# A change to a kernel

A Trainium2 kernel in raw Bass. Each change is traced through the code before it is run; then its result is given, and at the end why.

## The inputs

From the reference program:

~~~python
kernel_name = 'mk_lm_tower_d1_tok_ids512_r4_daef56'
~~~

The reference program's inputs, by name, type and shape:

~~~text
x: int32 [16, 256]
fside_BS_position: float32 [16, 256]
L0_tok_embeddings: float32 [3072, 128]
L0_tok_centers: float32 [3072]
L0_tok_log_variances: float32 [3072]
L0_attn_W_DQ: float32 [128, 64]
L0_attn_W_UQ: float32 [64, 256]
L0_attn_W_QR: float32 [64, 256]
L0_attn_W_DKV: float32 [128, 128]
L0_attn_W_UK: float32 [128, 64]
L0_attn_W_UV: float32 [128, 128]
L0_attn_W_KR: float32 [128, 64]
L0_attn_W_VR: float32 [128, 512]
L0_attn_W_O: float32 [512, 128]
L0_attn_q_ln_w: float32 [64]
L0_attn_kv_ln_w: float32 [128]
L0_attn_q_head_norm_w: float32 [64]
L0_attn_k_head_norm_w: float32 [64]
L0_ffn_w1: float32 [64, 128, 256]
L0_ffn_b1: float32 [64, 256]
L0_ffn_w2: float32 [64, 256, 128]
L0_ffn_b2: float32 [64, 128]
L0_ffn_router_w: float32 [128, 64]
L0_ffn_router_b: float32 [64]
~~~

## The kernel

This version passes the check below. Parts that the changes do not touch are left out, as marked.

~~~python
from contextlib import ExitStack
from dataclasses import dataclass
import numpy as np
import concourse.bass as bass
from concourse import mybir
F32 = mybir.dt.float32
F32R = mybir.dt.float32r
I32 = mybir.dt.int32
ACT = mybir.ActivationFunctionType
ALU = mybir.AluOpType
AX = mybir.AxisListType
P = 128
BATCH, SEQ, DIM = 16, 256, 128
TOKENS = BATCH * SEQ
TILES = TOKENS // P
# ... lines 16 to 28 left out
GT = 512
GROUPS = 4
SWEEP_TOKENS = GROUPS * GT
SWEEPS = TOKENS // SWEEP_TOKENS
# ... lines 33 to 39 stand in the diff
BLOCKS = 24
SLOTS = 256
# ... lines 42 to 52 left out
def after(eng, sem, value):
    if not isinstance(value, int) or value > 0:
        eng.wait_ge(sem, value)
def hold(eng, sem, value):
    eng.wait_ge(sem, value)
    if not isinstance(value, int):
# ... lines 59 to 72 left out
def repeat(eng, step, n, body=2):
    for t in range(body):
        step(t, t)
    with eng.Fori(1, n // body) as i:
        for b in range(body):
            step(i * body + b, b)
def in_range(t, n):
    return not isinstance(t, int) or 0 <= t < n
def lm_tower(nc, tok, pos, emb, centers, logvar, w_dq, w_uq, w_qr, w_dkv, w_uk, w_uv, w_kr, w_vr, w_o,
# ... lines 82 to 85 left out
    with ExitStack() as whole:
# ... lines 87 to 91 left out
        ident = keep("ident", [P, P])
        ones_row = keep("ones_row", [1, P])
        mv = keep("mv", [P, TILES, 2])
        rstd = keep("rstd", [P, TILES])
        ones = keep("ones", [P, P])
        with ExitStack() as attention:
# ... lines 98 to 121 left out
            with ExitStack() as tower:
                flag = tower.enter_context(nc.sbuf_tensor("flag", [1, 1], I32))
                e = embed_buffers(nc, tower)
                npos = tower.enter_context(nc.sbuf_tensor("npos", [P, TILES], F32))
# ... lines 126 to 132 left out
            with ExitStack() as mid:
# ... lines 134 to 140 left out
                neg_max = mid.enter_context(nc.sbuf_tensor("neg_max", [P, 4, HEADS], F32))
                rowsum = mid.enter_context(nc.sbuf_tensor("rowsum", [P, 4, HEADS], F32))
# ... lines 143 to 145 left out
                tile_copied = mid.enter_context(nc.semaphore("tile_copied"))
# ... lines 147 to 164 left out
                router, qk_normed, y_ready, mv_copied = attend(
# ... lines 166 to 210 left out
def embed_by_block(nc, tok, pos, centers, logvar, emb, e, ident, ones, ones_row, causal, npos, wsum, rsum, source, flag,
                   by_slot, mixed, mixed_rows, stored, scattered, load_weights):
    QUADS = TILES // QUAD
    LOADS = SLOT_TILES // QUAD
    table = e["table"]
    with ExitStack() as ctx:
        def sb(name, shape, dt=F32):
            return ctx.enter_context(nc.sbuf_tensor("b_" + name, shape, dt))
        def sem(name):
            handle = ctx.enter_context(nc.semaphore("b_" + name))
            numbers.append(handle.num)
            return handle
# ... lines 223 to 290 left out
        turned = sem("turned")
# ... lines 292 to 333 left out
        def _(pool):
            pool.memset(ident[:], 0.0).then_inc(consts, 1)
# ... lines 336 to 362 left out
        def _(act):
            act.wait_ge(blocks_in, 32)
            act.activation(block_exp[:], blocks[:, 1, :], ACT.Exp, scale=-1.0).then_inc(block_expd, 1)
            def squares(q):
# ... lines 367 to 369 left out
                for k in range(QUAD):
                    t = q * QUAD + k
                    last = act.activation(square[:, q % 2, k, :], of_tile(q, k)[:, 0:P], ACT.Square,
                                          bias=npos[:, t:t + 1])
                last.then_inc(squared, 1)
            def exponentials(q):
                act.wait_ge(z_ready, q + 1)
                act.activation(gauss[:, q * QUAD:(q + 1) * QUAD, :], z[:, q % 2], ACT.Exp).then_inc(gauss_ready, 1)
# ... lines 378 to 383 left out
            for i in range(LOADS):
                act.wait_ge(turned, i + 1)
# ... lines 386 to 501 left out
        def _(pe):
# ... lines 503 to 505 left out
            pe.transpose(ps_a[:, TILES:2 * TILES], abs_rows[:], ident[0:TILES, 0:TILES]).then_inc(pos_turned, 1)
# ... lines 507 to 527 left out
            def turn(i):
# ... lines 529 to 533 left out
                last.then_inc(turned, 1)
            def mix(i):
                pe.wait_ge(copied, i + 1)
                if i >= 2:
                    pe.wait_ge(mixed_copied, i - 1)
                for s in range(QUAD):
                    last = pe.matmul(ps_g[:, 2 + i % 2, s * DIM:(s + 1) * DIM], gauss_t[:, i % 2, s * P:(s + 1) * P],
                                     table[:, (i * QUAD + s) * P // SLOTS, :], start=True, stop=True)
                last.then_inc(mixed_ready, 1)
# ... lines 543 to 551 left out
def embed_general(nc, e, h, ident, npos, wsum_out, rsum_out, source, mixed_rows, stored, flag_of, spent):
# ... lines 553 to 555 left out
    with ExitStack() as ctx:
        def sb(name, shape, dt=F32):
            return ctx.enter_context(nc.sbuf_tensor("g_" + name, shape, dt))
        def sem(name):
            return ctx.enter_context(nc.semaphore("g_" + name))
# ... lines 561 to 577 left out
        turned = sem("turned")
# ... lines 579 to 589 left out
        def _(act):
            def square(t, r):
                if in_range(t, TILES):
                    after(act, chosen, t - (RING - 1))
                    act.activation(z[:, r, :], cent[:], ACT.Square, bias=npos[:, bass.ds(t, 1)]).then_inc(squared, 1)
            def exponential(t, r):
                if in_range(t, TILES):
                    act.wait_ge(z_ready, t + 1)
                    act.activation(gauss[:, r, :], z[:, r, :], ACT.Exp).then_inc(gauss_ready, 1)
            def copy_out(t, k):
                if in_range(t, TILES):
                    act.wait_ge(turned, t * PARTS + (k + 1))
                    after(act, product, (t - 1) * PARTS + (k + 1))
                    act.activation(gauss_t[:, k], ps_t[k][:], ACT.Copy).then_inc(copied, 1)
            def step(t, r):
                copy_out(t - 3, 0)
                square(t, r)
                copy_out(t - 3, 1)
                exponential(t - 1, (r - 1) % RING)
            def body(act):
                act.activation(neg_prec[:], neg_prec[:], ACT.Exp, scale=-1.0).then_inc(prec_exp, 1)
# ... lines 611 to 618 left out
        def _(pool):
            def step(t, r):
                pool.wait_ge(squared, t + 1)
                pool.tensor_tensor(z[:, r, :], z[:, r, :], neg_prec[:], ALU.mult).then_inc(z_ready, 1)
# ... lines 623 to 629 left out
        def _(dve):
# ... lines 631 to 642 left out
            def step(t, r):
# ... lines 644 to 664 left out
        def _(pe):
            def turn(t, r, k):
                if in_range(t, TILES):
# ... lines 668 to 672 left out
                    last.then_inc(turned, 1)
# ... lines 674 to 682 left out
            def step(t, r):
                for k in range(PARTS):
                    turn(t, r, k)
                    multiply(t - 1, (r - 1) % 2, k)
# ... lines 687 to 690 left out
def front(nc, block, signals, h, ident, ones, w, w_loaded, wsum, rsum, source, mixed_rows, stored, rows_back, qk, v_all,
          rms, rms_ready, res_added, tile_copied):
    QUADS = TILES // QUAD
# ... lines 694 to 703 left out
    with ExitStack() as ctx:
        def sb(name, shape, dt=F32):
            return ctx.enter_context(nc.sbuf_tensor("p_" + name, shape, dt))
        def sem(name):
            return signals.enter_context(nc.semaphore("p_" + name))
# ... lines 709 to 714 left out
        rstd = sb("rstd", [P, 2, QUAD])
        shift = sb("shift", [P, 2, QUAD])
        warm = sb("warm", [P, 1])
        halves = sb("halves", [P, 2])
        xn = sb("xn", [P, QUAD, DIM])
# ... lines 720 to 744 left out
        ln_ready = sem("ln_ready")
# ... lines 746 to 805 left out
        def _(act):
# ... lines 807 to 810 left out
            def norm_x(q):
                if in_range(q, QUADS):
                    act.wait_ge(ln_ready, q + 1)
                    after(act, x_turned, q)
                    for k in range(QUAD):
                        last = act.activation(xn[:, k, :], h[:, q * QUAD + k, :], ACT.Identity,
                                              scale=rstd[:, q % 2, k:k + 1], bias=shift[:, q % 2, k:k + 1])
                    last.then_inc(x_normed, 1)
            def copy_x(q):
                if in_range(q, QUADS):
                    act.wait_ge(x_turned, q + 1)
                    act.activation(x_t[:, q % 2], ps_xkv[:], ACT.Copy).then_inc(x_copied, 1)
# ... lines 823 to 834 left out
            def copy_tile(n):
                if in_range(n, TILES):
# ... lines 837 to 846 left out
                    act.activation(v_all[:, t, :], ps_rkv[:, b, RES_COLS:RES_COLS + KV_COLS][:, V_AT], ACT.Copy,
                                   scale=rms_of).then_inc(tile_copied, 1)
# ... lines 849 to 869 left out
        def _(dve):
            mark, settle, link = chain(dve, dve_step, 0)
            def statistics(q):
# ... lines 873 to 883 left out
            def deviations(q):
                if in_range(q, QUADS):
                    b = q % 2
                    dve.wait_ge(x_rooted, q + 1)
                    link(dve.reciprocal(rstd[:, b], x_root[:, b]))
                    dve.scalar_tensor_tensor(out=shift[:, b], in0=mean_var[:, b, :, 0], scalar=-1.0, in1=rstd[:, b],
                                             op0=ALU.mult, op1=ALU.mult).then_inc(ln_ready, 1)
# ... lines 891 to 963 left out
        def _(pe):
# ... lines 965 to 974 left out
            def turn_x(q):
                if in_range(q, QUADS):
                    pe.wait_ge(x_normed, q + 1)
                    after(pe, c_copied, q)
                    for k in range(QUAD):
                        last = pe.transpose(ps_xkv[:, k * P:(k + 1) * P], xn[:, k, :], ident[:])
                    last.then_inc(x_turned, 1)
# ... lines 982 to 1034 left out
def attend(nc, block, signals, h, ident, causal, w_out, k_scale, qk, v_all, rms, rms_ready, res_added, tile_copied, qkn, v_s, q_t,
           k_t, neg_max, rowsum, rinv, mv, make_router, last_head_sums, last_head_roots, last_head_rms):
    UNITS = 2 * BATCH
    FIRST_EXPS = 5
    with ExitStack() as ctx:
        def sb(name, shape, dt=F32):
            return ctx.enter_context(nc.sbuf_tensor(name, shape, dt))
        def sem(name):
            return signals.enter_context(nc.semaphore(name))
# ... lines 1044 to 1054 left out
        router = make_router(banks_s[0:2], banks_s[2:4], banks_p)
# ... lines 1056 to 1061 left out
        masked = sem("masked")
# ... lines 1063 to 1075 left out
        mv_copied = sem("mv_copied")
        def blocks_before(u, r):
            whole = u // 2 if isinstance(u, int) else (u - r % 2) // 2
            return whole * 3 + r % 2
        def all_steps(eng, step):
            for u in range(8):
                step(u, u % 4)
# ... lines 1083 to 1090 stand in the diff
                if in_range(u, UNITS):
                    q, s = r % 2, r // 2 % 2
                    act.wait_ge(k_turned, u + 1)
                    act.activation(k_t[:, s, q * P:(q + 1) * P], ps_ko[:, 0, :], ACT.Copy, scale=k_scale[:, 0:1]
                                   ).then_inc(k_copied, 1)
            def copy_p(u, r, k):
                if in_range(u, UNITS):
                    act.wait_ge(p_turned, blocks_before(u, r) + k + 1)
                    act.activation(p_t[:, k], ps_p[:], ACT.Copy).then_inc(p_copied, 1)
            def exps(u, r, heads_of):
                if in_range(u, UNITS):
# ... lines 1102 to 1104 left out
                    for n in heads_of:
                        last = act.activation(sm[:, r, n, 0:keys], sm[:, r, n, 0:keys], ACT.Exp,
                                              bias=neg_max[:, r, n:n + 1], accum_out=rowsum[:, r, n:n + 1])
                    if HEADS - 1 in heads_of:
                        last.then_inc(exp_done, 1)
            def copy_mv(u):
                if in_range(u, UNITS):
                    act.wait_ge(mv_ready, u + 4)
                    act.activation(mv[:, bass.ds(u, 4), :], mv_ring[:], ACT.Copy).then_inc(mv_copied, 1)
# ... lines 1114 to 1149 stand in the diff
                if in_range(u, UNITS):
                    after(pool, q_turned, u - 1)
# ... lines 1152 to 1154 left out
            def copy_v(u, r):
                if in_range(u, UNITS):
                    q, s = r % 2, r // 2 % 2
                    after(pool, mixed, u - 2 - q)
# ... lines 1159 to 1166 left out
            def step(u, r):
                norm_p(u - 3, (r - 3) % 4)
                copy_v(u - 3, (r - 3) % 4)
                norm_qk(u + 2, (r + 2) % 4)
            pool.wait_ge(rms_ready, 1)
# ... lines 1172 to 1177 stand in the diff
                if in_range(u, UNITS):
                    dve.wait_ge(q_turned, u + 1)
                    dve.tensor_copy(q_t[:, r % 2], ps_qy[:]).then_inc(q_copied, 1)
            def copy_o(u):
                if in_range(u, UNITS):
                    dve.wait_ge(mixed, u + 1)
                    dve.tensor_copy(o_t[:], ps_ko[:]).then_inc(o_copied, 1)
            def add_y(u):
                if in_range(u, UNITS):
                    dve.wait_ge(y_ready, u + 1)
                    dve.tensor_tensor(h[:, u, :], h[:, u, :], ps_qy[:, 0, :], ALU.add).then_inc(y_added, 1)
# ... lines 1189 to 1192 left out
            def mask(u, r):
                if in_range(u, UNITS):
                    q = r % 2
                    dve.wait_ge(scored, u + 1)
                    if q:
                        after(dve, p_turned, blocks_before(u - 4, r) + q + 1)
                    dve.tensor_tensor(sm[:, r, :, q * P:(q + 1) * P], ps_s[:, :, q * P:(q + 1) * P],
                                      causal[:].unsqueeze(1).broadcast_to([P, HEADS, P]), ALU.add
                                      ).then_inc(masked, 1)
            def maximum(u, r):
                if in_range(u, UNITS):
                    dve.wait_ge(masked, u + 1)
                    dve.tensor_reduce(neg_max[:, r, :], sm[:, r, :, 0:(r % 2 + 1) * P], AX.X, ALU.max, negate=True
                                      ).then_inc(max_ready, 1)
# ... lines 1207 to 1210 left out
            def statistics(u, slot):
                if in_range(u, UNITS):
                    hold(dve, y_added, u + 1)
                    if not isinstance(u, int) or u > 0:
                        hold(dve, mv_ready, u)
                    dve.bn_stats(stats[:], h[:, u, :]).then_inc(stats_ready, 1)
                    if slot == 0:
                        after(dve, mv_copied, u // 4)
                    hold(dve, stats_ready, u + 1)
# ... lines 1220 to 1233 stand in the diff
                mask(u, r)
                invert(u - 2, (r - 2) % 4)
                add_y(u - 5)
                statistics(u - 5, (r - 5) % 4)
                if isinstance(u, int) and u == 0:
                    last_head_sums(dve)
                if isinstance(u, int) and u == 1:
                    last_head_rms(dve)
# ... lines 1242 to 1249 stand in the diff
                if in_range(u, UNITS):
                    pe.wait_ge(o_copied, u + 1)
                    for j in range(GROUP):
                        last = pe.matmul(ps_qy[:, 0, :], o_t[:, j, :], w_out[:, j, :], start=(j == 0),
                                         stop=(j == GROUP - 1))
                    last.then_inc(y_ready, 1)
            def turn_p(u, r, k):
                if in_range(u, UNITS):
                    if k == 0:
                        pe.wait_ge(p_normed, u + 1)
                    after(pe, p_copied, blocks_before(u, r) + k)
                    for n in range(HEADS):
                        last = pe.transpose(ps_p[:, n, :], sm[:, r, n, k * P:(k + 1) * P], ident[:])
                    last.then_inc(p_turned, 1)
            def turn_q(u, r):
                if in_range(u, UNITS):
                    after(pe, y_added, u - 5)
                    after(pe, q_copied, u)
                    for j in range(GROUP):
                        last = pe.transpose(ps_qy[:, j, :], qkn[:, r % 2, KV * j:KV * (j + 1), :]
                                            .rearrange("p n d -> p (n d)"), ident[:])
                    last.then_inc(q_turned, 1)
            def turn_k(u, r):
                if in_range(u, UNITS):
                    pe.wait_ge(qk_normed, u + 1)
                    after(pe, o_copied, u - 5)
                    after(pe, k_copied, u)
                    pe.transpose(ps_ko[:, 0, :], qkn[:, r % 2, HEADS:NH, :].rearrange("p n d -> p (n d)"), ident[:]
                                 ).then_inc(k_turned, 1)
            def mix(u, r):
# ... lines 1280 to 1294 left out
            def score(u, r):
                if in_range(u, UNITS):
# ... lines 1297 to 1299 left out
                    after(pe, masked, u)
                    for n in (n for pair in range(GROUP) for n in (pair, pair + GROUP)):
                        at = slice(n // GROUP * HD, (n // GROUP + 1) * HD)
                        last = pe.matmul(ps_s[:, n, 0:(q + 1) * P], q_t[at, q, n % GROUP, :],
                                         k_t[at, s, 0:(q + 1) * P], start=True, stop=True)
# ... lines 1305 to 1334 stand in the diff
        self.nc, self.at = nc, at
    def __call__(self, name, shape, dt=F32):
# ... lines 1337 to 1342 left out
@dataclass
class Routing:
# ... lines 1345 to 1351 stand in the diff
    second_exps: object
    weigh: object
    copy_comb: object
    low_x: object
    shifted_of: object
# ... lines 1357 to 1363 stand in the diff
    turn_x: object
    logit: object
    turn_b1: object
    turn_comb: object
    hi_ready: object
    x_used: object
    exp_one: object
    b1_copied: object
    comb_copied: object
def routing(nc, signals, sb, lasting, ps_x, ps_l, ps_c, h, ident, ones_row, router_rev, router_b_rev, mv, rstd, x_hi,
            x_lo, comb_t, y_sum, f, b_t):
    QT = GT // P
    QUADS = TILES // QT
    HC = HIDDEN // P
    PART_TILES = (slice(0, TILES - QT), slice(TILES - QT, TILES))
    def sem(name):
        return signals.enter_context(nc.semaphore(name))
# ... lines 1381 to 1383 left out
    root_of = sb("r_root", [P, TILES])
    shift = sb("r_shift", [P, TILES])
    warm = sb("r_warm", [P, 1])
    xn = sb("r_xn", [P, 2, QT, DIM])
    x_s = sb("x_s", [P, 2, GT])
    neg_max = sb("r_neg_max", [P, 2, QT])
    e1 = sb("e1", [P, 2, QT, EXPERTS])
    s1 = sb("s1", [P, 2, QT])
    neg_s1 = sb("neg_s1", [P, QT])
    neg_r1 = sb("neg_r1", [P, 2, QT])
    neg_p_early = sb("neg_p", [P, 2, QT, EXPERTS])
    e2_early = sb("e2", [P, 2, QT, EXPERTS])
    comb = lasting("comb", [P, 2, QT, EXPERTS])
    left = lasting("left", [P, QT, EXPERTS])
    low = lasting("low", [P, QT, 8])
    top = lasting("top", [P, 2, QT, EXPERTS])
    s2 = lasting("s2", [P, QT])
    r2 = lasting("r2", [P, 2, QT])
    half_group = QT * EXPERTS
    loads = sem("r_loads")
    var_eps = sem("r_var_eps")
    rooted = sem("r_rooted")
# ... lines 1406 to 1412 stand in the diff
    x_used = sem("x_used")
    logits = sem("logits")
# ... lines 1415 to 1418 left out
    exp_two = sem("exp_two")
# ... lines 1420 to 1428 left out
    def kept(early, group, q):
        if q < EARLY:
            return early[:, q % 2]
        at = slice((q - EARLY) % 2 * half_group, ((q - EARLY) % 2 + 1) * half_group)
        return y_sum[:, SWEEPS - 1, group + (q - EARLY) // 2, at].rearrange("p (k e) -> p k e", k=QT)
# ... lines 1434 to 1437 left out
    def spread(of_tile):
        return of_tile.unsqueeze(2).broadcast_to([P, QT, EXPERTS])
    def load_router(sp):
        sp.dma_start(rw[:], router_rev).then_inc(loads, 16)
        sp.dma_start(rb[:], router_b_rev.rearrange("(a n) -> a n", a=1)).then_inc(loads, 16)
# ... lines 1443 to 1465 stand in the diff
        if in_range(q, QUADS):
            b = q % 2
            act.wait_ge(turned, q + 1)
            after(act, x_used, q - 1)
            act.activation(x_s[:, b], ps_x[b], ACT.Copy).then_inc(x_copied, 1)
            act.activation(x_hi[:, cols(q)], ps_x[b], ACT.Copy).then_inc(hi_ready, 1)
    def first_exps(act, q):
        if in_range(q, QUADS):
            b = q % 2
            act.wait_ge(max_ready, q + 1)
            for k in range(QT):
                last = act.activation(e1[:, b, k, :], ps_l[b][:, k * EXPERTS:(k + 1) * EXPERTS], ACT.Exp,
                                      bias=neg_max[:, b, k:k + 1], accum_out=s1[:, b, k:k + 1])
            last.then_inc(exp_one, 1)
    def second_exps(act, q):
        if in_range(q, QUADS):
            b = q % 2
            act.wait_ge(p_ready, q + 1)
            for k in range(QT):
                last = act.activation(e2(q)[:, k, :], neg_p(q)[:, k, :], ACT.Exp, scale=-1.0,
                                      bias=neg_r1[:, b, k:k + 1])
            last.then_inc(exp_two, 1)
    def weigh(act, q):
        if in_range(q, QUADS):
            b = q % 2
            act.wait_ge(r2_ready, q + 1)
            after(act, comb_turned, q - 1)
            for k in range(QT):
                last = act.activation(comb[:, b, k, :], top[:, b, k, :], ACT.Copy, scale=r2[:, b, k:k + 1])
            last.then_inc(comb_ready, 1)
    def copy_comb(act, q):
        if in_range(q, QUADS):
            act.wait_ge(comb_turned, q + 1)
            act.activation(comb_t[:, cols(q)], ps_c[q % 2][0:EXPERTS], ACT.Copy).then_inc(comb_copied, 1)
    def low_x(pool, q):
        pool.wait_ge(hi_ready, q + 1)
        pool.tensor_tensor(x_lo[:, cols(q)], x_s[:, q % 2], x_hi[:, cols(q)].bitcast(F32), ALU.subtract
                           ).then_inc(x_used, 1)
    def shifted_of(dve, part):
        at = PART_TILES[part]
        dve.tensor_scalar(shifted[:, at], mv[:, at, 1], LN_EPS, None, ALU.add).then_inc(var_eps, 1)
    def deviations(dve, part):
        at = PART_TILES[part]
        dve.wait_ge(rooted, part + 1)
        dve.reciprocal(rstd[:, at], root_of[:, at]).then_inc(ln_step, 1)
        dve.wait_ge(ln_step, part + 1)
        dve.scalar_tensor_tensor(out=shift[:, at], in0=mv[:, at, 0], scalar=-1.0, in1=rstd[:, at], op0=ALU.mult,
                                 op1=ALU.mult).then_inc(ln_ready, 1)
    def maximum(dve, q):
        if in_range(q, QUADS):
            b = q % 2
            dve.wait_ge(logits, q + 1)
            dve.tensor_reduce(neg_max[:, b], ps_l[b][:, 0:QT * EXPERTS].rearrange("p (k e) -> p k e", k=QT),
                              AX.X, ALU.max, negate=True).then_inc(max_ready, 1)
    def probabilities(dve, q):
# ... lines 1521 to 1528 stand in the diff
            dve.reciprocal(neg_r1[:, b], neg_s1[:]).then_inc(p_step, 1)
            dve.wait_ge(p_step, 2 * q + 2)
            dve.tensor_tensor(neg_p(q), e1[:, b], spread(neg_r1[:, b]), ALU.mult).then_inc(p_ready, 1)
    def choose_round(dve, q, n):
        taken, op = ROUNDS_OF_CHOICE[n]
        before = q * (2 * len(ROUNDS_OF_CHOICE) + 2)
        source = left if taken else neg_p(q)
        if n == 0:
            after(dve, comb_ready, q - 1)
            dve.wait_ge(p_ready, q + 1)
        for half, tiles in enumerate((range(0, QT // 2), range(QT // 2, QT))):
# ... lines 1540 to 1549 left out
    def choose_end(dve, q):
        b, rounds = q % 2, len(ROUNDS_OF_CHOICE)
        before = q * (2 * rounds + 2)
        dve.wait_ge(top_step, before + 2 * rounds)
        dve.wait_ge(exp_two, q + 1)
        dve.scalar_tensor_tensor(out=top[:, b], in0=left[:], scalar=MARK, in1=e2(q), op0=ALU.is_gt,
                                 op1=ALU.mult).then_inc(top_step, 1)
        dve.wait_ge(top_step, before + 2 * rounds + 1)
# ... lines 1558 to 1565 stand in the diff
        dve.wait_ge(b1_turned, 1)
        dve.tensor_copy(b_t[:], ps_c[1][:, 0:(HC + 1) * EXPERTS].rearrange("p (c e) -> p c e", c=HC + 1)
# ... lines 1568 to 1577 stand in the diff
            last.then_inc(turned, 1)
    def logit(pe, q):
        if in_range(q, QUADS):
            b = q % 2
            pe.wait_ge(loads, 32)
            after(pe, exp_one, q - 1)
            pe.matmul(ps_l[b][:, 0:QT * EXPERTS], ones_row[:],
                      rb[:].unsqueeze(1).broadcast_to([1, QT, EXPERTS]), start=True, stop=False)
            pe.wait_ge(x_copied, q + 1)
            for k in range(QT):
                last = pe.matmul(ps_l[b][:, k * EXPERTS:(k + 1) * EXPERTS], x_s[:, b, k * P:(k + 1) * P], rw[:],
                                 start=False, stop=(k == QT - 1))
            last.then_inc(logits, 1)
    def turn_b1(pe):
        pe.wait_ge(f["b1_in"], 16)
        pe.wait_ge(f["b2_in"], 16)
        for c in range(HC):
            pe.transpose(ps_c[1][:, c * EXPERTS:(c + 1) * EXPERTS], f["b1_rows"][:, c * P:(c + 1) * P],
                         ident[0:EXPERTS, 0:EXPERTS])
        last = pe.transpose(ps_c[1][:, HC * EXPERTS:(HC + 1) * EXPERTS], f["b2_rows"][:], ident[0:EXPERTS, 0:EXPERTS])
        last.then_inc(b1_turned, 1)
    def turn_comb(pe, q):
        if in_range(q, QUADS):
            after(pe, comb_copied, q - 1)
            pe.wait_ge(comb_ready, q + 1)
# ... lines 1603 to 1614 stand in the diff
        router.load_router(sp)
        loader.biases(sp)
# ... lines 1617 to 1619 left out
        for q in range(EARLY):
            loader.write_rows(sp, router, q)
            sp.wait_ge(f["rows_out"], 16 * (q + 1))
            for r in range(WRING):
# ... lines 1624 to 1707 stand in the diff
        return ctx.enter_context(nc.semaphore(name))
    return {
# ... lines 1710 to 1754 left out
def experts(nc, block, signals, middle, high, h, ident, x_hi, x_lo, f, loader, b_t, gelu_out, weighed, y_sum, router,
# ... lines 1756 to 1760 left out
    STEPS = GROUPS * EXPERTS
# ... lines 1762 to 1767 left out
    with ExitStack() as ctx:
        def sem(name):
            return signals.enter_context(nc.semaphore(name))
# ... lines 1771 to 1773 left out
        warm = high("f_warm", [P, 1])
# ... lines 1775 to 1834 left out
        def _(pool):
            def add(w, s, r):
                g = r % GROUPS
                pool.wait_ge(weigh_done, w * STEPS + s + 1)
                if not isinstance(s, int) or s >= 2 * GROUPS:
# ... lines 1840 to 1842 left out
            def rest(E, r):
                if in_range(E, SWEEPS * EXPERTS):
                    rest_of_weights(pool, f, r, f["hi_rounded"], E - (SPLIT_EARLY - 1))
            def step(w, i, r):
                if r % GROUPS == 2:
                    rest(w * EXPERTS + i * WRING + r // GROUPS + 3, (r // GROUPS + 3) % WRING)
                add(w, i * BODY + r, r)
            rest(SPLIT_EARLY, SPLIT_EARLY)
            for w in range(SWEEPS):
                for r in range(BODY):
                    if r >= GROUPS:
                        step(w, 0, r)
                    elif r == 2:
                        rest(w * EXPERTS + 3, 3)
                with pool.Fori(1, BODIES if w < SWEEPS - 1 else BODIES - 1) as i:
                    for r in range(BODY):
                        step(w, i, r)
            for r in range(BODY):
                step(SWEEPS - 1, BODIES - 1, r)
        @block.scalar
        def _(act):
            def gelu(S, e, r):
                if not isinstance(S, int) or S >= GELUS:
                    act.wait_ge(lo_ready, S - (GELUS - 1))
                hold(act, hidden, S + 1)
                for c in range(HC):
                    last = act.activation(gelu_out[:, r % GELUS, c, :], ps_h[:, r % 2, c, :], ACT.Gelu,
                                          bias=b_t[:, c, bass.ds(e, 1)])
                last.then_inc(gelu_done, 1)
            def high(S, r):
                if not isinstance(S, int) or S >= 0:
                    act.wait_ge(gelu_done, S + 1)
                    if not isinstance(S, int) or S >= RING:
                        act.wait_ge(summed, S - (RING - 1))
                    act.activation(g_hi[:, r % RING], gelu_out[:, r % GELUS], ACT.Copy).then_inc(hi_ready, 1)
            def round_ahead(E, r, loaded):
                if in_range(E, SWEEPS * EXPERTS):
                    act.wait_ge(f["w_in"][r], loaded)
                    if not isinstance(E, int) or E >= WRING:
                        act.wait_ge(summed, (E - (WRING - 1)) * GROUPS)
                    act.activation(f["w_hi"][:, r], f["w_raw"][:, r], ACT.Copy).then_inc(f["hi_rounded"], 1)
# ... lines 1884 to 1889 stand in the diff
                    ahead = r // GROUPS + SPLIT_EARLY
                    round_ahead(w * EXPERTS + i * WRING + ahead, ahead % WRING,
                                (w * ROUNDS + i + ahead // WRING) * 32 + 32)
                high(S - 1, (r - 1) % BODY)
# ... lines 1894 to 1899 stand in the diff
                    step(w, 0, r)
                bodies(act, w, lambda i, r: step(w, i, r))
            high(SWEEPS * STEPS - 1, BODY - 1)
        @block.vector
        def _(dve):
            def weigh(w, i, r):
                s, g, k = i * BODY + r, r % GROUPS, r // GROUPS
                S = w * STEPS + s
                if w == 0 and isinstance(i, int) and i == 0:
# ... lines 1909 to 1912 left out
                if isinstance(s, int) and s < GROUPS:
                    to = y_sum[:, w, g, :]
                else:
                    to = weighed[:, r % 2, :]
                    if not isinstance(s, int) or s >= GROUPS + 2:
# ... lines 1918 to 1920 left out
                dve.wait_ge(summed, S + 1)
# ... lines 1922 to 1925 left out
            def low(S, r):
                if not isinstance(S, int) or 0 <= S < SWEEPS * STEPS:
                    dve.wait_ge(hi_ready, S + 1)
                    dve.tensor_tensor(g_lo[:, r % RING], gelu_out[:, r % GELUS], g_hi[:, r % RING].bitcast(F32),
                                      ALU.subtract).then_inc(lo_ready, 1)
            def add_y(w, g):
                dve.wait_ge(y_turned, w * GROUPS + (g + 1))
                tiles = slice(w * (GROUPS * GTILES) + g * GTILES, w * (GROUPS * GTILES) + (g + 1) * GTILES)
                dve.tensor_tensor(h[:, tiles, :], h[:, tiles, :], ps_t[:, g % 2, :].rearrange("p (t d) -> p t d", d=DIM),
                                  ALU.add).then_inc(y_added, 1)
            def step(w, i, r):
                weigh(w, i, r)
                low(w * STEPS + i * BODY + r + 2, (r + 2) % BODY)
                if w == 0 and isinstance(i, int) and 1 <= i < WOVEN - 1 and r % GROUPS == 1:
                    q, n = EARLY + (i - 1) // 2, (i - 1) % 2 * WRING + r // GROUPS
                    if n < len(ROUNDS_OF_CHOICE):
                        router.choose_round(dve, q, n)
                    else:
                        router.choose_end(dve, q)
# ... lines 1945 to 1953 left out
            for g in range(GROUPS):
                add_y(SWEEPS - 1, g)
        @block.tensor
        def _(pe):
            def tokens(w, g):
                return slice(w * SWEEP_TOKENS + g * GT, w * SWEEP_TOKENS + (g + 1) * GT)
            def first(S, e, w, r, reuse):
# ... lines 1961 to 1963 left out
                if reuse:
                    pe.wait_ge(gelu_done, S - 1)
# ... lines 1966 to 1972 left out
            def second(S, r, reuse):
                k, slot, to = r // GROUPS, r % RING, ps_y[:, r % YS, :]
                pe.wait_ge(lo_ready, S + 1)
                if reuse:
                    pe.wait_ge(weigh_done, S - (YS - 1))
# ... lines 1978 to 1987 left out
            def turn_y(w, g):
# ... lines 1989 to 1994 left out
                for t in range(GTILES):
                    last = pe.transpose(ps_t[:, g % 2, t * P:(t + 1) * P], y_sum[:, w, g, t * P:(t + 1) * P], ident[:])
                last.then_inc(y_turned, 1)
            pe.wait_ge(router.hi_ready, QUADS_OF_ROUTE)
            pe.wait_ge(router.x_used, QUADS_OF_ROUTE)
            pe.wait_ge(router.exp_one, QUADS_OF_ROUTE)
# ... lines 2001 to 2006 stand in the diff
                    if w and GROUPS - 1 <= r < 2 * GROUPS - 1:
                        turn_y(w - 1, r - (GROUPS - 1))
                if w == 0:
                    for i in range(1, WOVEN):
                        for r in range(BODY):
                            pair(w, i, r)
                            if quad_of(i) and r == 6:
                                router.turn_comb(pe, quad_of(i))
# ... lines 2015 to 2057 left out
~~~

## The check

Each version is built for the chip and then run in the instruction-level simulator with its race detector on. The run must end, and the outputs must be finite and agree with the reference within bounds. A version can fail by a data race, a semaphore race, a deadlock, NaN or inf, wrong values, a read of memory that it has not written, or a refusal by the build. The simulator fills memory that was never written with NaN and refuses most reads of bytes that still belong to an earlier tile.

## Change 1, to the kernel above

~~~diff
--- before.py
+++ after.py
@@ -33,7 +33,7 @@
 WRING = 4
 SPLIT_EARLY = 2
 EARLY = GROUPS
-FIRST_LATE_NORM = 3
+HALF_OF_CHOICE = 4
 ROUNDS_OF_CHOICE = [(taken, op) for taken in range(0, DROPPED, 8) for op in ("max", "marks", "take")
                     if op != "marks" or DROPPED - taken < 8]
 PARTS = 2
@@ -1083,8 +1083,9 @@
             with eng.Fori(2, (UNITS - 4) // 4) as i:
                 for r in range(4):
                     step(i * 4 + r, r)
-            for u in range(UNITS - 4, UNITS + 5):
+            for u in range(UNITS - 4, UNITS + 2):
                 step(u, u % 4)
+        EVEN, ODD = UNITS - 2, UNITS - 1
         @block.scalar
         def _(act):
             def copy_k(u, r):
@@ -1114,36 +1115,30 @@
             def step(u, r):
                 if r == 1:
                     copy_mv(u - 9)
-                if isinstance(u, int) and u == UNITS + 3:
-                    router.first_exps(act, 0)
                 copy_p(u - 4, r, 0)
                 copy_k(u + 1, (r + 1) % 4)
                 exps(u - 2, (r - 2) % 4, range(FIRST_EXPS, HEADS))
-                if isinstance(u, int) and u == UNITS + 3:
-                    router.copy_x(act, 1)
                 if r % 2:
                     copy_p(u - 4, r, 1)
                 exps(u - 1, (r - 1) % 4, range(0, FIRST_EXPS))
                 if isinstance(u, int) and u == 0:
                     last_head_roots(act)
-                if isinstance(u, int) and u == UNITS + 1:
-                    router.root(act, 0)
-                    router.norm(act, 0)
-                    router.warm_exp(act)
-                if isinstance(u, int) and u == UNITS + 2:
-                    router.copy_x(act, 0)
-                    router.norm(act, 1)
-                if isinstance(u, int) and u == UNITS + 3:
-                    router.second_exps(act, 0)
-                    router.norm(act, 2)
             copy_k(0, 0)
             all_steps(act, step)
+            copy_p(EVEN, EVEN % 4, 0)
+            router.root(act, 0)
+            router.warm_exp(act)
+            copy_p(ODD, ODD % 4, 0)
+            copy_p(ODD, ODD % 4, 1)
+            router.copy_x(act, 0)
+            router.first_exps(act, 0)
+            router.copy_x(act, 1)
+            router.second_exps(act, 0)
+            copy_mv(UNITS - 4)
             router.first_exps(act, 1)
             router.copy_x(act, 2)
-            router.second_exps(act, 1)
-            router.first_exps(act, 2)
-            router.copy_x(act, 3)
-            copy_mv(UNITS - 4)
+            router.root(act, 1)
+            router.warm_exp(act)
         @block.gpsimd
         def _(pool):
             def norm_qk(u, r):
@@ -1172,6 +1167,7 @@
             norm_qk(0, 0)
             norm_qk(1, 1)
             all_steps(pool, step)
+            step(UNITS + 2, 2)
         @block.vector
         def _(dve):
             def copy_q(u, r):
@@ -1220,14 +1216,6 @@
                     dve.bn_aggr(mv_ring[:, slot, :], stats[:]).then_inc(mv_ready, 1)
             def step(u, r):
                 copy_o(u - 5)
-                if isinstance(u, int) and u == UNITS + 3:
-                    router.maximum(dve, 0)
-                    router.probabilities(dve, 0)
-                    router.choose(dve, 0)
-                    router.maximum(dve, 1)
-                if isinstance(u, int) and u == UNITS + 4:
-                    router.probabilities(dve, 1)
-                    router.choose(dve, 1)
                 copy_q(u, r)
                 maximum(u - 1, (r - 1) % 4)
                 copy_far(u, r)
@@ -1242,8 +1230,20 @@
                 if isinstance(u, int) and u == UNITS + 1:
                     dve.wait_ge(mv_copied, UNITS // 4 - 1)
                     router.shifted_of(dve, 0)
-                    router.deviations(dve, 0)
+            def last_of(u):
+                add_y(u)
+                statistics(u, u % 4)
             all_steps(dve, step)
+            copy_o(EVEN - 1)
+            last_of(EVEN - 1)
+            router.deviations(dve, 0)
+            copy_o(EVEN)
+            last_of(EVEN)
+            router.maximum(dve, 0)
+            router.probabilities(dve, 0)
+            copy_o(ODD)
+            router.maximum(dve, 1)
+            last_of(ODD)
         @block.tensor
         def _(pe):
             def project_out(u):
@@ -1305,30 +1305,32 @@
                     last.then_inc(scored, 1)
             def step(u, r):
                 v = u - 4
-                if isinstance(u, int) and u == UNITS + 4:
-                    router.turn_x(pe, 2)
                 turn_p(v, r, 0)
-                if isinstance(u, int) and u == UNITS + 3:
-                    router.turn_x(pe, 1)
                 turn_k(u + 1, (r + 1) % 4)
                 score(u, r)
                 if r % 2:
                     turn_p(v, r, 1)
                 project_out(u - 5)
-                if isinstance(u, int) and u == UNITS + 2:
-                    pe.wait_ge(masked, UNITS)
-                    router.turn_x(pe, 0)
-                if isinstance(u, int) and u == UNITS + 3:
-                    router.logit(pe, 1)
                 mix(v, r)
-                if isinstance(u, int) and u == UNITS + 2:
-                    router.logit(pe, 0)
                 turn_q(u + 1, (r + 1) % 4)
             turn_k(0, 0)
             turn_q(0, 0)
             pe.wait_ge(res_added, TILES)
             pe.wait_ge(tile_copied, TILES)
             all_steps(pe, step)
+            turn_p(EVEN, EVEN % 4, 0)
+            project_out(EVEN - 1)
+            mix(EVEN, EVEN % 4)
+            turn_p(ODD, ODD % 4, 0)
+            project_out(EVEN)
+            turn_p(ODD, ODD % 4, 1)
+            pe.wait_ge(masked, UNITS)
+            router.turn_x(pe, 0)
+            router.logit(pe, 0)
+            mix(ODD, ODD % 4)
+            router.turn_x(pe, 1)
+            router.logit(pe, 1)
+            project_out(ODD)
         return router, qk_normed, y_ready, mv_copied
 class Place:
     def __init__(self, nc, at):
@@ -1345,7 +1347,6 @@
     load_router: object
     root: object
     norm: object
-    norm_late: object
     warm_exp: object
     copy_x: object
     first_exps: object
@@ -1357,7 +1358,8 @@
     deviations: object
     maximum: object
     probabilities: object
-    choose: object
+    choose_first: object
+    choose_rest: object
     choose_round: object
     choose_end: object
     copy_b1: object
@@ -1406,7 +1408,6 @@
     ln_step = sem("r_ln_step")
     ln_ready = sem("r_ln_ready")
     normed = sem("r_normed")
-    normed_late = sem("r_normed_late")
     turned = sem("r_turned")
     x_copied = sem("r_x_copied")
     hi_ready = sem("hi_ready")
@@ -1443,23 +1444,14 @@
     def root(act, part):
         act.wait_ge(var_eps, part + 1)
         act.activation(root_of[:, PART_TILES[part]], shifted[:, PART_TILES[part]], ACT.Sqrt).then_inc(rooted, 1)
-    def norm(act, q):
-        if in_range(q, QUADS):
-            act.wait_ge(ln_ready, 2 if q == QUADS - 1 else 1)
-            after(act, turned, q - 1)
-            for k in range(QT):
-                t = q * QT + k
-                last = act.activation(xn[:, q % 2, k, :], h[:, t, :], ACT.Identity, scale=rstd[:, t:t + 1],
-                                      bias=shift[:, t:t + 1])
-            last.then_inc(normed, 1)
-    def norm_late(pool, q):
+    def norm(pool, q):
         pool.wait_ge(ln_ready, 2 if q == QUADS - 1 else 1)
-        pool.wait_ge(turned, q - 1)
+        after(pool, turned, q - 1)
         for k in range(QT):
             t = q * QT + k
             last = pool.tensor_scalar(xn[:, q % 2, k, :], h[:, t, :], rstd[:, t:t + 1], shift[:, t:t + 1], ALU.mult,
                                       ALU.add)
-        last.then_inc(normed_late, 1)
+        last.then_inc(normed, 1)
     def warm_exp(act):
         act.activation(warm[:], root_of[:, 0:1], ACT.Exp, scale=0.0)
     def copy_x(act, q):
@@ -1521,8 +1513,7 @@
         if in_range(q, QUADS):
             b = q % 2
             dve.wait_ge(exp_one, q + 1)
-            if q >= EARLY + 2:
-                dve.wait_ge(exp_two, q - 1)
+            after(dve, exp_two, q - 1)
             dve.scalar_tensor_tensor(out=neg_s1[:], in0=s1[:, b], scalar=-2.0, in1=s1[:, b], op0=ALU.mult,
                                      op1=ALU.add).then_inc(p_step, 1)
             dve.wait_ge(p_step, 2 * q + 1)
@@ -1558,8 +1549,11 @@
         dve.tensor_reduce(s2[:], top[:, b], AX.X, ALU.add).then_inc(top_step, 1)
         dve.wait_ge(top_step, before + 2 * rounds + 2)
         dve.reciprocal(r2[:, b], s2[:]).then_inc(r2_ready, 1)
-    def choose(dve, q):
-        for n in range(len(ROUNDS_OF_CHOICE)):
+    def choose_first(dve, q):
+        for n in range(HALF_OF_CHOICE):
+            choose_round(dve, q, n)
+    def choose_rest(dve, q):
+        for n in range(HALF_OF_CHOICE, len(ROUNDS_OF_CHOICE)):
             choose_round(dve, q, n)
         choose_end(dve, q)
     def copy_b1(dve):
@@ -1568,10 +1562,7 @@
                         ).then_inc(b1_copied, 1)
     def turn_x(pe, q):
         if in_range(q, QUADS):
-            if q < FIRST_LATE_NORM:
-                pe.wait_ge(normed, q + 1)
-            else:
-                pe.wait_ge(normed_late, q - FIRST_LATE_NORM + 1)
+            pe.wait_ge(normed, q + 1)
             after(pe, hi_ready, q - 1)
             for k in range(QT):
                 last = pe.transpose(ps_x[q % 2][:, k * P:(k + 1) * P], xn[:, q % 2, k, :], ident[:])
@@ -1603,12 +1594,12 @@
             for k in range(QT):
                 last = pe.transpose(ps_c[q % 2][0:EXPERTS, k * P:(k + 1) * P], comb[:, q % 2, k, :], ident[:])
             last.then_inc(comb_turned, 1)
-    return Routing(load_router, root, norm, norm_late, warm_exp, copy_x, first_exps, second_exps, weigh, copy_comb,
-                   low_x, shifted_of, deviations, maximum, probabilities, choose, choose_round, choose_end, copy_b1, turn_x, logit, turn_b1, turn_comb,
+    return Routing(load_router, root, norm, warm_exp, copy_x, first_exps, second_exps, weigh, copy_comb,
+                   low_x, shifted_of, deviations, maximum, probabilities, choose_first, choose_rest, choose_round,
+                   choose_end, copy_b1, turn_x, logit, turn_b1, turn_comb,
                    hi_ready, x_used, exp_one, b1_copied, comb_copied)
 def route(block, router, qk_normed, y_ready, mv_copied, comb_t, comb_rows, f, loader):
     QUADS = TOKENS // GT
-    HALF_OF_CHOICE = 4
     @block.sync
     def _(sp):
         sp.wait_ge(qk_normed, TILES)
@@ -1624,84 +1615,88 @@
                 loader.first_row(sp, r, q)
     @block.scalar
     def _(act):
+        router.second_exps(act, 1)
+        router.first_exps(act, 2)
+        router.copy_x(act, 3)
+        router.first_exps(act, 3)
         router.weigh(act, 0)
         router.second_exps(act, 2)
-        router.first_exps(act, 3)
         router.copy_x(act, 4)
+        router.first_exps(act, 4)
+        router.copy_comb(act, 0)
+        router.copy_x(act, 5)
         router.weigh(act, 1)
-        router.copy_comb(act, 0)
         router.second_exps(act, 3)
-        router.root(act, 1)
-        router.warm_exp(act)
-        router.first_exps(act, 4)
-        router.copy_x(act, 5)
-        router.weigh(act, 2)
-        router.copy_comb(act, 1)
         router.second_exps(act, 4)
         router.first_exps(act, 5)
+        router.copy_comb(act, 1)
         router.copy_x(act, 6)
+        router.second_exps(act, 5)
+        router.first_exps(act, 6)
+        router.weigh(act, 2)
+        router.copy_x(act, 7)
         router.copy_comb(act, 2)
-        router.weigh(act, 3)
-        router.second_exps(act, 5)
-        router.copy_x(act, 7)
-        router.first_exps(act, 6)
-        router.copy_comb(act, 3)
+        router.first_exps(act, 7)
         router.second_exps(act, 6)
-        router.first_exps(act, 7)
         router.second_exps(act, 7)
     @block.gpsimd
     def _(pool):
-        for q in range(QUADS):
-            if q + FIRST_LATE_NORM < QUADS - 1:
-                router.norm_late(pool, q + FIRST_LATE_NORM)
-            if q == EARLY + 1:
-                router.norm_late(pool, QUADS - 1)
-            router.low_x(pool, q)
-            if EARLY - SPLIT_EARLY <= q < EARLY:
-                r = q - (EARLY - SPLIT_EARLY)
+        router.norm(pool, 0)
+        router.norm(pool, 1)
+        for q in range(2, QUADS):
+            router.norm(pool, q)
+            router.low_x(pool, q - 2)
+            if QUADS - SPLIT_EARLY <= q:
+                r = q - (QUADS - SPLIT_EARLY)
                 round_weights(pool, f, r, r, 32)
                 rest_of_weights(pool, f, r, f["hi_copied"], r + 1)
+        router.low_x(pool, QUADS - 2)
+        router.low_x(pool, QUADS - 1)
     @block.vector
     def _(dve):
+        router.probabilities(dve, 1)
+        dve.wait_ge(mv_copied, TILES // 4)
+        router.shifted_of(dve, 1)
         router.maximum(dve, 2)
-        router.copy_b1(dve)
+        router.choose_first(dve, 0)
+        router.deviations(dve, 1)
         router.probabilities(dve, 2)
         router.maximum(dve, 3)
-        router.choose(dve, 2)
+        router.choose_rest(dve, 0)
+        router.copy_b1(dve)
+        router.choose_first(dve, 1)
         router.probabilities(dve, 3)
-        dve.wait_ge(mv_copied, TILES // 4)
-        router.shifted_of(dve, 1)
         router.maximum(dve, 4)
-        for n in range(len(ROUNDS_OF_CHOICE)):
-            if n == HALF_OF_CHOICE:
-                router.probabilities(dve, 4)
-                router.maximum(dve, 5)
-                router.deviations(dve, 1)
-            router.choose_round(dve, 3, n)
-        router.choose_end(dve, 3)
+        router.choose_rest(dve, 1)
+        router.probabilities(dve, 4)
+        router.maximum(dve, 5)
+        router.choose_first(dve, 2)
         router.probabilities(dve, 5)
         router.maximum(dve, 6)
+        router.choose_rest(dve, 2)
         router.probabilities(dve, 6)
         router.maximum(dve, 7)
+        router.choose_first(dve, 3)
         router.probabilities(dve, 7)
+        router.choose_rest(dve, 3)
     @block.tensor
     def _(pe):
+        router.turn_x(pe, 2)
+        router.logit(pe, 2)
         router.turn_b1(pe)
-        router.logit(pe, 2)
         router.turn_x(pe, 3)
         router.logit(pe, 3)
+        router.turn_x(pe, 4)
         router.turn_comb(pe, 0)
-        router.turn_x(pe, 4)
         router.logit(pe, 4)
+        router.turn_x(pe, 5)
         pe.wait_ge(router.b1_copied, 1)
         router.turn_comb(pe, 1)
-        router.turn_x(pe, 5)
         router.logit(pe, 5)
-        router.turn_comb(pe, 2)
         router.turn_x(pe, 6)
         router.logit(pe, 6)
+        router.turn_comb(pe, 2)
         router.turn_x(pe, 7)
-        router.turn_comb(pe, 3)
         router.logit(pe, 7)
 def expert_buffers(nc, ctx, low, high):
     def sem(name):
@@ -1884,6 +1879,8 @@
             def step(w, i, r):
                 S, e = w * STEPS + i * BODY + r, i * WRING + r // GROUPS
                 gelu(S, e, r)
+                if isinstance(S, int) and S == 0:
+                    router.copy_comb(act, EARLY - 1)
                 if w == 0 and quad_of(i) and r == 2:
                     router.weigh(act, quad_of(i))
                 if r % GROUPS == 1:
@@ -1894,6 +1891,7 @@
                 if w == 0 and quad_of(i) and r == 8:
                     router.copy_comb(act, quad_of(i))
             act.activation(warm[:], ident[:, 0:1], ACT.Gelu)
+            router.weigh(act, EARLY - 1)
             act.wait_ge(router.b1_copied, 1)
             for w in range(SWEEPS):
                 for r in range(BODY):
@@ -2001,6 +1999,8 @@
             for w in range(SWEEPS):
                 start = w * STEPS
                 for r in range(BODY):
+                    if w == 0 and r == 2:
+                        router.turn_comb(pe, EARLY - 1)
                     if w or r >= LAG:
                         second(start + r - LAG, (r - LAG) % BODY, w > 0 or r - LAG >= YS)
                     first(start + r, w * EXPERTS + r // GROUPS, w, r, w > 0 or r >= 2)
~~~

### Trace

1. The hunks, in order.
   - Constants: `FIRST_LATE_NORM` goes and `HALF_OF_CHOICE = 4` becomes global.
   - `all_steps`: the last u drops from UNITS+4 = 36 to 33, on all engines.
   - ACT tail: `copy_p` for 30 and 31 written out; `root`, `warm_exp`, `copy_x`, `first_exps`, `second_exps` and `copy_mv` reordered. It touches root_of, warm, x_s, x_hi, e1, s1, `rooted`.
   - Pool tail: one extra `step(34, 2)`.
   - DVE tail: `copy_o`, `add_y`, `statistics` for 29 to 31, with router work between.
   - PE tail: `turn_p`, `mix`, `project_out` for the last units, with `turn_x` and `logit`.
   - Router: every `norm` moves to Pool with one semaphore `normed`; `choose` is split; `probabilities` waits on `exp_two` from q = 2.
   - `route`: all five queues reordered. `experts`: `weigh(3)`, `turn_comb(3)` and `copy_comb(3)` move in.

2. Are the trips cut from `all_steps` all replaced? At u = 33 ACT does `copy_p(29)` and `exps(31)`; the tail adds blocks 46, 47, 48 (`blocks_before(30,2)` = 45, `blocks_before(31,3)` = 46). DVE ends with `copy_o(28)`, `add_y(28)`, `statistics(28)`; the tail adds 29, 30, 31. PE ends with `project_out(28)`, `mix(29)`; the tail adds `project_out` 29 to 31 and `mix` 30 and 31. Pool `step(34,2)` adds `norm_p(31)` and `copy_v(31)`. Nothing is lost.

3. Can `project_out(30)` overwrite ps_qy before `add_y(29)` reads it? It waits `o_copied` 31. `copy_o(30)` stands on DVE after `last_of(29)`, whose `hold(dve, y_added, u + 1)` waits for that add. The same chain covers `copy_o(31)` against o_t, since `add_y(30)` waited `y_ready` 31.

4. ACT tail, lines in order: `copy_p(EVEN, EVEN % 4, 0)`, `router.root(act, 0)`, `router.warm_exp(act)`. `root(0)` waits `var_eps` 1, then writes `root_of[:, PART_TILES[part]]`, which is columns 0 to 27, and increments `rooted`. The next ACT instruction is `act.activation(warm[:], root_of[:, 0:1], ACT.Exp, scale=0.0)`. It reads column 0, which `root(0)` has just written. Is there a wait between them? `warm_exp` contains none, and ACT waits for neither `rooted` nor anything that follows from it.

5. What ordered this pair earlier? The removed block was `router.root(act, 0)`, `router.norm(act, 0)`, `router.warm_exp(act)`. The ACT `norm` began with `act.wait_ge(ln_ready, ...)` for 1. `ln_ready` 1 comes from `deviations(0)`, after `dve.wait_ge(rooted, part + 1)`. So ACT had passed a wait that implied completion of `root(0)`. The change moves `norm` to Pool, and that wait leaves with it.

6. Does the ACT queue itself order a write before the next read? The Trainium skill's Vector page measures that same-engine program order does not make read-after-write safe without a semaphore, and includes a stale ScalarE accumulator output among its cases. Its ScalarE page says back-to-back ACTIVATEs overlap by about 93 ns. The kernel guards such pairs elsewhere: ACT `high` has `act.wait_ge(gelu_done, S + 1)` before it reads gelu_out, which ACT itself wrote; `deviations` waits `ln_step` between two DVE instructions. Column 0 is therefore read unordered after its write. That `warm` is a throwaway result does not remove the conflicting access.

7. Is the second pair, `root(act, 1)` then `warm_exp`, the same fault? `root(1)` writes columns 28 to 31; `warm_exp` reads column 0. The bytes are disjoint. By then `first_exps(0)` has waited for `max_ready`, which is downstream of `deviations(0)` on DVE, so `root(0)` is complete. Only the first pair conflicts.

8. Can `probabilities(2)` overwrite `neg_p_early[0]` before `choose_rest(0)` needs it? `source = left if taken else neg_p(q)`; taken = 0 gives at most three rounds, n = 0 to 2, all inside `choose_first`. `choose_end` reads left and e2. ACT's reader `second_exps(0)` is covered by `after(dve, exp_two, q - 1)`, value 1. `e2_early[0]` is rewritten by `second_exps(2)`, placed after `weigh(0)`, which waits `r2_ready` 1. This closes.

9. PSUM and x buffers: `turn_x(0)` writes the score banks after `pe.wait_ge(masked, UNITS)`. `turn_x(q)` waits `hi_ready` q-1; `logit(q)` waits `exp_one` q-1. x_s[b] for q = 4 is rewritten after `turn_x(4)`, which stands behind `logit(3)` and hence `logit(2)`; matmuls complete in program order. Pool `norm(2)` reuses xn[0] after `turned` 1.

10. Is `tensor_scalar` with two [P,1] operands on Pool legal? h, rstd, shift and xn are SBUF tensors, and the same instruction stood in `norm_late`. For q = 0 to 6 it reads tiles 0 to 27, covered by `ln_ready` 1; q = 7 waits 2.

11. Deadlock, first trips: `logit(0)` needs `copy_x(0)`, which follows `copy_p(31,1)`, whose `turn_p` precedes `turn_x(0)` on PE. DVE `maximum(1)` needs `logit(1)`, reached after `mix(31)`; that needs `copy_p(31,1)`, already issued. Then `project_out(31)`, `last_of(31)`, `copy_mv(28)` follow.

12. Middle trip, q = 4: `probabilities(4)` waits `exp_two` 3, from `second_exps(2)` after `weigh(0)`, which needs `choose_rest(0)`, earlier on DVE. `copy_x(4)` waits `x_used` 3, from `low_x(2)` after `norm(4)`, which waits `turned` 3. It moves.

13. Last trip: `copy_x(7)` waits for `turn_x(7)`, after `turn_comb(2)`, which needs `weigh(2)`, before it on ACT. In `experts`, `copy_comb(3)` at S = 0 waits for `turn_comb(3)` at r = 2. If LAG were 1, `second(0)` would stand before it and need ACT's later `high(0)`. LAG is in left-out lines, so this stays open and is not counted.

14. Weighing: counts, banks and buffers rotate correctly, and no cycle shows in the printed lines. The unordered write and read of root_of column 0, adjacent on ACT, exists on every schedule and is met before the routing block. The forecast is that the race detector should report a data race at the first `warm_exp`. The main doubt is whether the detector tracks this same-engine pair; the kernel's own guards suggest that it does.

Verdict before the run: it fails with a data race (chance of passing: 12 in 100).

### Result

The version failed with a data race.

~~~text
RaceCondition: Single-core race (core 0)
READ(r_root_3212) without proper synchronization with prior op WRITE(r_root_3212) which is Activation instruction #636, but this READ is only synchronized with Activation instructions through #634.
Prior Instruction I-3512 : ACT Activation wait:S[r_var_eps]>=1 out=[dt.float32@r_root_3212_set:[[32, 128], [1, 28]]] in=[dt.float32@r_shifted_3211_set:[[32, 128], [1, 28]], 0, 1, 0] func=ActivationFunctionType.Sqrt  update:S[r_rooted]++1
Current Instruction I-3513 : ACT Activation out=[dt.float32@r_warm_3214_set:[[1, 128], [1, 1]]] in=[dt.float32@r_root_3212_set:[[32, 128], [1, 1]], 0, 0, 0] func=ActivationFunctionType.Exp 
~~~

## Trying a fix

Steps 4 to 6 found this. I-3512 is `root(0)`, Activation #636, writing 28 columns of root_of; I-3513 is `warm_exp`, reading column 0 while synchronized only through #634. The repair must break or order that dependency. Reading the long-finished `ident` instead cures both calls.

~~~diff
--- before.py
+++ after.py
@@ -1454,5 +1454,5 @@
         last.then_inc(normed, 1)
     def warm_exp(act):
-        act.activation(warm[:], root_of[:, 0:1], ACT.Exp, scale=0.0)
+        act.activation(warm[:], ident[:, 0:1], ACT.Exp, scale=0.0)
     def copy_x(act, q):
         if in_range(q, QUADS):
~~~

The throwaway Exp no longer touches root_of, and `ident` is a constant that `experts` already reads in the same way. PE transposes with it long before, so its writes should be ordered before ACT here. No count or buffer size changes. The remaining risk is a second fault hidden behind this one: the reordered routing queues, and the value of LAG in left-out lines, on which `copy_comb` of EARLY - 1 depends. Chance of passing: 77 in 100.

The patched version passed the check.

The run confirms that reading `ident` removes the race, and nothing else then stopped the check; the patched version was not run on a chip. The patch cures the fault: it removes the dependency and adds no wait, so it gives up neither an overlap nor a part of the change. "cures both calls" is too wide, since the second call reads column 0 while `root(1)` writes columns 28 to 31, and had no fault. A wait on ACT for `rooted` 1 before the first `warm_exp` would also order the pair; it was not run.

## Why change 1 failed

The deciding rule is in the message: the detector demands proper synchronization, such as a covering wait or an explicit drain, even within ACT. The Trainium skill's Vector page agrees that same-engine program order does not make a read-after-write safe. Before the change, the wait on `ln_ready` in the ACT `norm` stood between the two calls and protected them.

A chip would likely be unharmed: the early read cannot alter `root_of`, and no printed line reads the router's `warm`, though some lines are left out. Not run.

The trace in hindsight. The forecast was right. Steps 4 and 5 decided it. Step 1 is false in "all five queues reordered": the diff reorders four in `route` (scalar, gpsimd, vector, tensor), and the sync queue appears only as context. Step 13 rested on the left-out `LAG`; the patched version's pass settles that no such hang occurs. Step 14's doubt, whether the detector tracks a same-engine pair, is settled by the message. Step 8 leans partly on left-out lines of `choose_round`; its closing fits the pass.

To carry over. When work moves from one engine to another, list the waits that leave the first queue, and check whether any later read or write there relied on them, even a dummy read of bytes that the same queue wrote.
